# A change to a kernel

A Trainium2 kernel in Tile for eight cores. Each change is traced through the code before it is run; then its result is given, and at the end why.

## The inputs

From the reference program:

~~~python
kernel_name = 'mk_seq_preln_d1_jaxref_r4_848234'
_drawn_inputs = setup_float32
def setup_float32(seed: int=0):
    np.random.seed(seed)
    _w = jnp.asarray
    def _L0_attn_setup():
        import jax, jax.numpy as jnp
        import numpy as np
        N_EMBD = 256
        N_HEAD = 16
        HEAD_DIM = N_EMBD // N_HEAD
        LATENT_DIM = N_EMBD // 2
        B, T = (4, 512)
        key = jax.random.key(0)
        ks = jax.random.split(key, 5)
        def init(k, fan_in, fan_out):
            bound = 1.0 / np.sqrt(fan_in)
            return jax.random.uniform(k, (fan_in, fan_out), jnp.float32, -bound, bound)
        return {'x': jax.random.normal(ks[0], (B, T, N_EMBD), jnp.float32), 'Wc_down': init(ks[1], N_EMBD, LATENT_DIM), 'Wq_up': init(ks[2], LATENT_DIM, N_EMBD), 'Wkv_up': init(ks[3], LATENT_DIM, 2 * HEAD_DIM), 'Wc_proj': init(ks[4], N_EMBD, N_EMBD)}
    _L0_attn_in = _L0_attn_setup()
    def _L0_ffn_setup():
        import jax, jax.numpy as jnp
        import numpy as np
        B, S, N_EMBD = (4, 1024, 256)
        HIDDEN = 4 * N_EMBD
        M_BITS_FC = 3
        M_BITS_PROJ = 3
        BLOCK_K = 32
        def block_quant(v, m_bits, bk):
            *lead, K = v.shape
            vb = v.reshape(*lead, K // bk, bk)
            amax = jnp.max(jnp.abs(vb), axis=-1, keepdims=True)
            tiny = jnp.asarray(2.0 ** (-126), v.dtype)
            e = jnp.floor(jnp.log2(jnp.maximum(amax, tiny)))
            scale = jnp.exp2(e - m_bits)
            q = jnp.round(vb / scale) * scale
            q = vb + jax.lax.stop_gradient(q - vb)
            return q.reshape(v.shape)
        def lowprec_linear(x, w, b, m_bits, bk):
            xq = block_quant(x, m_bits, bk)
            wq = block_quant(w, m_bits, bk)
            return jnp.einsum('bsk,nk->bsn', xq, wq) + b
        key = jax.random.key(0)
        k0, k1, k2 = jax.random.split(key, 3)
        x = jax.random.normal(k0, (B, S, N_EMBD), jnp.float32)
        w_fc = jax.random.normal(k1, (HIDDEN, N_EMBD), jnp.float32) * (1.0 / np.sqrt(N_EMBD))
        b_fc = jnp.zeros((HIDDEN,), jnp.float32)
        w_proj = jax.random.normal(k2, (N_EMBD, HIDDEN), jnp.float32) * (1.0 / np.sqrt(HIDDEN))
        b_proj = jnp.zeros((N_EMBD,), jnp.float32)
        return {'x': x, 'w_fc': w_fc, 'b_fc': b_fc, 'w_proj': w_proj, 'b_proj': b_proj}
    _L0_ffn_in = _L0_ffn_setup()
    _d = {'L0_attn_x': _L0_attn_in['x'], 'L0_attn_Wc_down': _L0_attn_in['Wc_down'], 'L0_attn_Wq_up': _L0_attn_in['Wq_up'], 'L0_attn_Wkv_up': _L0_attn_in['Wkv_up'], 'L0_attn_Wc_proj': _L0_attn_in['Wc_proj'], 'L0_ffn_w_fc': _L0_ffn_in['w_fc'], 'L0_ffn_b_fc': _L0_ffn_in['b_fc'], 'L0_ffn_w_proj': _L0_ffn_in['w_proj'], 'L0_ffn_b_proj': _L0_ffn_in['b_proj']}
    _x0 = _d['L0_attn_x']
    _d['L0_attn_x'] = jax.random.normal(jax.random.fold_in(jax.random.key(0), 1), (8, 1024, 256), dtype=_x0.dtype)
    del _x0
    return _d
def setup_float32(seed=0):
    import zlib
    import numpy as np
    out = dict(_drawn_inputs(seed))
    spreads = {'L0_ffn_b_fc': (0.0, 0.1), 'L0_ffn_b_proj': (0.0, 0.1)}
    factors = {}
    for name, (base, spread) in spreads.items():
        noise = np.random.default_rng([zlib.crc32(name.encode()), seed]).standard_normal(out[name].shape)
        drawn = base * np.exp(spread * noise) if base else spread * noise
        out[name] = jnp.asarray(drawn.astype(out[name].dtype))
    for name, factor in factors.items():
        out[name] = (out[name] * factor).astype(out[name].dtype)
    return out
def setup_inputs():
    return {k: jnp.asarray(v).astype(jnp.bfloat16) for k, v in setup_float32(0).items()}
~~~

## The kernel

This version passes the check below. Lines that stand in the diff are not repeated here, as marked.

~~~python
from concourse import mybir
from concourse.masks import make_identity
F32 = mybir.dt.float32
BF = mybir.dt.bfloat16
I32 = mybir.dt.int32
# ... lines 6 to 18 stand in the diff
    x = ins["L0_attn_x"][0]
    wc, wq, wkv, wp = (ins["L0_attn_" + n] for n in ("Wc_down", "Wq_up", "Wkv_up", "Wc_proj"))
    wfc, bfc, wpr, bpr = (ins["L0_ffn_" + n] for n in ("w_fc", "b_fc", "w_proj", "b_proj"))
# ... lines 22 to 29 stand in the diff
    ):
        x_sb = cst.tile([128, NT, C], BF, name="x_sb")
        xr = x.rearrange("(i p) c -> p i c", p=128)
        nc.sync.dma_start(out=x_sb[:, 0:1], in_=xr[:, 0:1])
        wc_sb = cst.tile([128, 2, 128], BF, name="wc_sb")
        nc.scalar.dma_start(out=wc_sb[:], in_=wc[:, :].rearrange("(k p) l -> p k l", p=128))
        wq_sb = cst.tile([128, 256], BF, name="wq_sb")
        nc.scalar.dma_start(out=wq_sb[:], in_=wq[:, :])
        wkv_sb = cst.tile([128, 32], BF, name="wkv_sb")
# ... lines 39 to 249 stand in the diff
~~~

## The check

Each version is built for the chip and then run in the instruction-level simulator with its race detector on. The run must end, and the outputs must be finite and agree with the reference within bounds. A version can fail by a data race, a semaphore race, a deadlock, NaN or inf, wrong values, a read of memory that it has not written, or a refusal by the build. The simulator fills memory that was never written with NaN and refuses most reads of bytes that still belong to an earlier tile. Tile gives a tile its slot at its first write; tiles of one tag take their slots in the order in which the code first writes them, while other ready work may be reordered; a deadlock over slots is found when the kernel is built.

## Change 1, to the kernel above

~~~diff
--- before.py
+++ after.py
@@ -6,13 +6,81 @@
 ACT = mybir.ActivationFunctionType
 ALU = mybir.AluOpType
 AX = mybir.AxisListType
+ENG = mybir.EngineType
 T = 1024
 C = 256
 NT = 8
 H = 16
 HID = 1024
+LAST = NT - 1
+GELU_AT = (6, 12, 6)
 def input_shard_spec():
-    return {"L0_attn_x": (("core_a", "core_b", "hbm"), None, None)}
+    ax = ("core_a", "core_b", "hbm")
+    return {"L0_attn_x": (ax, None, None), "L0_ffn_w_fc": (ax, None), "L0_ffn_w_proj": (None, ax)}
+class Order:
+    LAT = {"PE": 200, "V": 150, "S": 170, "G": 110, "D": 0}
+    SAME = {"PE": 0, "V": 127, "S": 120, "G": 100, "D": 0}
+    def __init__(self, caps):
+        self.ops, self.caps = [], caps
+    def op(self, eng, cost, fn, deps=(), alloc=None, free=()):
+        self.ops.append((eng, cost, fn, [d for d in deps if d is not None], alloc, tuple(free)))
+        return len(self.ops) - 1
+    def run(self):
+        n = len(self.ops)
+        succ = [[] for _ in range(n)]
+        for k, o in enumerate(self.ops):
+            for d in o[3]:
+                succ[d].append(k)
+        path = [0] * n
+        for k in range(n - 1, -1, -1):
+            o = self.ops[k]
+            best = 0
+            for s in succ[k]:
+                lat = self.SAME[o[0]] if self.ops[s][0] == o[0] else self.LAT[o[0]]
+                best = max(best, lat + path[s])
+            path[k] = best + o[1]
+        left = [len(o[3]) for o in self.ops]
+        ready = [0] * n
+        free_at = {}
+        pool = dict(self.caps)
+        releases = []
+        waiting = {k for k in range(n) if left[k] == 0}
+        order, t = [], 0
+        while waiting:
+            for r in [r for r in releases if r[0] <= t]:
+                releases.remove(r)
+                pool[r[1]] += 1
+            done = False
+            for k in sorted(waiting, key=lambda k: -path[k]):
+                eng, cost, fn, deps, alloc, free = self.ops[k]
+                if ready[k] > t or (eng != "D" and free_at.get(eng, 0) > t):
+                    continue
+                if alloc and pool[alloc] == 0:
+                    continue
+                if alloc:
+                    pool[alloc] -= 1
+                end = t + cost
+                if eng != "D":
+                    free_at[eng] = end
+                for f in free:
+                    releases.append((end + (0 if eng == "PE" else self.LAT[eng]), f))
+                for s in succ[k]:
+                    lat = self.SAME[eng] if self.ops[s][0] == eng else self.LAT[eng]
+                    ready[s] = max(ready[s], end + lat)
+                    left[s] -= 1
+                    if left[s] == 0:
+                        waiting.add(s)
+                waiting.remove(k)
+                order.append(k)
+                done = True
+                break
+            if not done:
+                nxt = [ready[k] for k in waiting] + list(free_at.values()) + [r[0] for r in releases]
+                t = min(x for x in nxt if x > t)
+        self.span = max(free_at.values())
+        for k in order:
+            if self.ops[k][2]:
+                self.ops[k][2]()
 def kernel(tc, ins, outs):
     nc = tc.nc
     V, S, G, PE = nc.vector, nc.scalar, nc.gpsimd, nc.tensor
@@ -22,8 +90,8 @@
     out = outs[0]
     with (
         tc.sbuf_pool(name="const", bufs=1) as cst,
-        tc.sbuf_pool(name="work", bufs=2) as wk,
-        tc.sbuf_pool(name="prob", bufs=6) as pp,
+        tc.sbuf_pool(name="work", bufs=NT) as wk,
+        tc.sbuf_pool(name="prob", bufs=12) as pp,
         tc.psum_pool(name="big", bufs=2) as psb,
         tc.psum_pool(name="avp", bufs=1) as psa,
         tc.psum_pool(name="misc", bufs=3) as psm,
@@ -39,211 +107,352 @@
         nc.sync.dma_start(out=wkv_sb[:], in_=wkv[:, :])
         nc.sync.dma_start(out=x_sb[:, 1:4], in_=xr[:, 1:4])
         nc.sync.dma_start(out=x_sb[:, 4:8], in_=xr[:, 4:8])
+        ws_sb = cst.tile([128, 512], BF, name="ws_sb")
+        nc.sync.dma_start(out=ws_sb[:, 0:256], in_=wfc[:, :])
+        nc.sync.dma_start(out=ws_sb[:, 256:512].rearrange("p (n k) -> p n k", n=2), in_=wpr[:, :].rearrange("(n p) k -> p n k", p=128))
         wp_sb = cst.tile([128, 2, 256], BF, name="wp_sb")
-        nc.scalar.dma_start(out=wp_sb[:], in_=wp[:, :].rearrange("(k p) c -> p k c", p=128))
-        wfc_sb = cst.tile([128, 8, 256], BF, name="wfc_sb")
-        nc.sync.dma_start(out=wfc_sb[:], in_=wfc[:, :].rearrange("(n p) k -> p n k", p=128))
-        wpr_sb = cst.tile([128, 2, 1024], BF, name="wpr_sb")
-        nc.sync.dma_start(out=wpr_sb[:], in_=wpr[:, :].rearrange("(n p) k -> p n k", p=128))
-        bfc_sb = cst.tile([1, HID], BF, name="bfc_sb")
-        nc.scalar.dma_start(out=bfc_sb[:], in_=bfc[:].unsqueeze(0))
+        nc.sync.dma_start(out=wp_sb[:], in_=wp[:, :].rearrange("(k p) c -> p k c", p=128))
+        bfc_sb = cst.tile([33, 512], BF, name="bfc_sb")
+        G.memset(bfc_sb[:], 0.0)
         bpr_sb = cst.tile([128, C], BF, name="bpr_sb")
-        nc.scalar.dma_start(out=bpr_sb[:], in_=bpr[:].unsqueeze(0).to_broadcast([128, C]))
+        nc.sync.dma_start(out=bfc_sb[0:1], in_=bfc[0:512].unsqueeze(0))
+        nc.sync.dma_start(out=bfc_sb[32:33], in_=bfc[512:1024].unsqueeze(0))
+        nc.sync.dma_start(out=bpr_sb[:], in_=bpr[:].unsqueeze(0).to_broadcast([128, C]))
+        warm = cst.tile([128, 512], BF, name="warm")
+        V.memset(warm[:], 0.0)
         idn = cst.tile([128, 128], BF, name="idn")
         make_identity(nc, idn[:])
-        nidn = cst.tile([128, 128], BF, name="nidn")
-        V.tensor_scalar(nidn[:], idn[:], -1.0, None, op0=ALU.mult)
-        ones = cst.tile([1, 128], BF, name="ones")
-        V.memset(ones[:], 1.0)
-        sel = cst.tile([1, 4, 32], BF, name="sel")
-        V.memset(sel[:], 0.0)
-        V.memset(sel[:, :, 16:17], 1.0)
         wq_pad = cst.tile([128, 16, 32], BF, name="wq_pad")
         V.memset(wq_pad[:], 0.0)
-        V.tensor_copy(wq_pad[:, :, 0:16], wq_sb[:].rearrange("p (h d) -> p h d", d=16))
         wk_pad = cst.tile([128, 4, 32], BF, name="wk_pad")
         V.memset(wk_pad[:], 0.0)
-        V.tensor_copy(wk_pad[:, :, 0:16], wkv_sb[:, 0:16].unsqueeze(1).to_broadcast([128, 4, 16]))
+        ones = cst.tile([33, 128], BF, name="ones")
+        V.memset(ones[:], 1.0)
+        prm = cst.tile([128, 32, 4], BF, name="prm")
+        bfc_p = cst.tile([33, 4, 32, 4], BF, name="bfc_p")
+        mhalf = cst.tile([128, 2], F32, name="mhalf")
+        G.memset(mhalf[:], -0.5)
         qT = cst.tile([128, NT, 4, 128], BF, name="qT")
         kT = cst.tile([128, NT, 128], BF, name="kT")
-        v_ext = cst.tile([128, NT, 17], BF, name="v_ext")
+        v_ext = cst.tile([128, NT, 32], BF, name="v_ext")
+        V.memset(v_ext[:], 0.0)
         V.memset(v_ext[:, :, 16:17], 1.0)
         latT = cst.tile([128, NT, 128], BF, name="latT")
+        rcs = cst.tile([128, NT, H], F32, name="rcs")
+        st1 = cst.tile([128, NT, 6], F32, name="st1")
+        mv1 = cst.tile([128, NT, 2], F32, name="mv1")
+        rs1 = cst.tile([128, NT], F32, name="rs1")
         obuf = cst.tile([128, NT, C], BF, name="obuf")
         every = cst.tile([128, 8, NT, C], BF, name="every")
-        def rstd_of(mv, n, tag):
-            v = wk.tile([128, n], F32, name=f"v{tag}")
-            V.tensor_scalar(v[:], mv[:, :, 1], 1e-5, None, op0=ALU.add)
-            sh = wk.tile([128, n], I32, name=f"sh{tag}")
-            V.tensor_scalar(sh[:], v[:].bitcast(I32), 1, None, op0=ALU.logical_shift_right)
-            y0 = wk.tile([128, n], I32, name=f"y0{tag}")
-            V.tensor_scalar(y0[:], sh[:], -1.0, float(0x5F3759DF), op0=ALU.mult, op1=ALU.add)
-            w = y0[:].bitcast(F32)
-            for it, c in enumerate((3.0, 12.0, 768.0)):
-                t = wk.tile([128, n], F32, name=f"t{it}{tag}")
-                V.tensor_tensor(out=t[:], in0=w, in1=w, op=ALU.mult)
-                V.tensor_tensor(out=t[:], in0=t[:], in1=v[:], op=ALU.mult)
-                w2 = wk.tile([128, n], F32, name=f"w{it}{tag}")
-                V.scalar_tensor_tensor(out=w2[:], in0=t[:], scalar=c, in1=w, op0=ALU.subtract, op1=ALU.mult)
-                w = w2[:]
-            r = wk.tile([128, n], F32, name=f"r{tag}")
-            V.tensor_scalar(r[:], w, -1.0 / 8192.0, None, op0=ALU.mult)
-            return r
-        def magic(am, n, tag):
-            e = wk.tile([128, n], I32, name=f"e{tag}")
-            V.tensor_scalar(e[:], am.bitcast(I32), 0x7F800000, None, op0=ALU.bitwise_and)
-            cm = wk.tile([128, n], BF, name=f"cm{tag}")
-            V.tensor_scalar(cm[:], e[:].bitcast(F32), 2.0 ** -126, 24.0, op0=ALU.max, op1=ALU.mult)
-            return cm
-        def quantT(ps, z, cm, b0, nb):
-            for b in range(nb):
-                o = ps[:, b * 128:(b + 1) * 128]
-                PE.matmul(o, lhsT=z[:, (b0 + b) * 128:(b0 + b + 1) * 128], rhs=idn[:], start=True, stop=False, skip_group_check=True)
-                for q in range(4):
-                    PE.matmul(o[32 * q:32 * q + 32, :], lhsT=cm[:, 4 * (b0 + b) + q:4 * (b0 + b) + q + 1].to_broadcast([128, 32]),
-                              rhs=nidn[:], start=False, stop=True, skip_group_check=True, tile_position=(0, 32 * q))
-        def qkv(i):
-            st = wk.tile([128, 6], F32, name="st1")
-            V.bn_stats(out=st[:], in_=x_sb[:, i])
-            mv = wk.tile([128, 1, 2], F32, name="mv1")
-            V.bn_aggr(out=mv[:, 0], in_=st[:])
-            r = rstd_of(mv, 1, "l1")
-            xn = wk.tile([128, C], BF, name="xn")
-            V.tensor_scalar(xn[:], x_sb[:, i], mv[:, 0, 0:1], r[:], op0=ALU.subtract, op1=ALU.mult)
-            tp = psm.tile([128, 2, 128], BF, name="tp", tag="m")
-            for k in range(2):
-                PE.transpose(tp[:, k], xn[:, k * 128:(k + 1) * 128], idn[:])
-            xnT = wk.tile([128, 2, 128], BF, name="xnT")
-            V.tensor_copy(xnT[:], tp[:])
-            lp = psm.tile([128, 128], F32, name="lp", tag="m")
-            for k in range(2):
-                PE.matmul(lp[:], lhsT=wc_sb[:, k], rhs=xnT[:, k], start=(k == 0), stop=(k == 1))
-            V.tensor_copy(latT[:, i], lp[:])
-            kp = psm.tile([128, 256], F32, name="kp", tag="m")
-            PE.matmul(kp[:, 0:128], lhsT=wk_pad[:].rearrange("p g d -> p (g d)"), rhs=latT[:, i], start=True, stop=False)
-            PE.matmul(kp[:, 0:128], lhsT=sel[:].rearrange("p g d -> p (g d)"), rhs=ones[:], start=False, stop=True)
-            V.tensor_copy(kT[:, i], kp[:, 0:128])
-            vp = psm.tile([128, 16], F32, name="vp", tag="m")
-            PE.matmul(vp[:], lhsT=latT[:, i], rhs=wkv_sb[:, 16:32], start=True, stop=True)
-            V.tensor_copy(v_ext[:, i, 0:16], vp[:])
-            qp = psm.tile([128, 4, 128], F32, name="qp", tag="m")
-            for a in range(4):
-                PE.matmul(qp[:, a], lhsT=wq_pad[:, 4 * a:4 * a + 4].rearrange("p g d -> p (g d)"), rhs=latT[:, i], start=True, stop=True)
-            V.tensor_copy(qT[:, i], qp[:])
-        w1T = cst.tile([128, 2, HID], BF, name="w1T")
-        w2T = cst.tile([128, 8, C], BF, name="w2T")
-        def quant_weights():
-            for (w, nr, nk, dst) in ((wfc_sb, 8, 256, w1T), (wpr_sb, 2, 1024, w2T)):
-                nb = nk // 32
-                for r in range(nr):
-                    am = wk.tile([128, nb], F32, name=f"wam{nk}")
-                    V.tensor_reduce(am[:], w[:, r].rearrange("p (b k) -> p b k", k=32), axis=AX.X, op=ALU.max, apply_absolute_value=True)
-                    cm = magic(am[:], nb, f"w{nk}")
-                    z = wk.tile([128, nk], BF, name=f"wz{nk}")
-                    G.tensor_tensor(out=z[:].rearrange("p (b k) -> p b k", k=32), in0=w[:, r].rearrange("p (b k) -> p b k", k=32),
-                                    in1=cm[:].unsqueeze(2).to_broadcast([128, nb, 32]), op=ALU.add)
-                    for b0 in range(0, nk // 128, 4):
-                        nbk = min(4, nk // 128)
-                        ps = psm.tile([128, nbk * 128], F32, name="wps", tag="m")
-                        quantT(ps[:], z[:], cm, b0, nbk)
-                        V.tensor_copy(dst[:, b0:b0 + nbk, r * 128:(r + 1) * 128], ps[:].rearrange("p (b n) -> p b n", n=128))
-        def attn(i):
-            av = psa.tile([128, H, 17], F32, name="av")
-            first = True
-            js = [i] + list(range(i))
-            for j in js:
-                for half in range(2):
-                    sp = psb.tile([128, 2, 512], F32, name="sp", tag="b")
-                    for gb in range(2):
-                        g = 2 * half + gb
-                        PE.matmul(sp[:, gb], lhsT=kT[32 * g:32 * g + 17, j], rhs=qT[32 * g:32 * g + 17, i], start=True, stop=True,
-                                  tile_position=(32 * g, 0))
-                    p = pp.tile([128, 2, 4, 128], BF, name="p")
-                    S.activation(p[:].rearrange("p g a t -> p (g a t)"), sp[:].rearrange("p g n -> p (g n)"), ACT.Exp, scale=0.25)
-                    if j == i:
-                        pf = p[:].rearrange("p g a t -> p (g a) t")
-                        G.affine_select(out=pf, in_=pf, pattern=[[0, 8], [1, 128]], compare_op=ALU.is_ge, fill=0.0, base=0, channel_multiplier=-1)
-                    for gb in range(2):
-                        for a in range(4):
-                            h = 4 * a + 2 * half + gb
-                            PE.matmul(av[:, h], lhsT=p[:, gb, a], rhs=v_ext[:, j], start=first, stop=(j == js[-1]), skip_group_check=True)
-                            first = False
-            return av
-        def mid(i, av):
-            rc = wk.tile([128, H], F32, name="rc")
-            V.reciprocal(rc[:], av[:, :, 16])
-            y = wk.tile([128, H, 16], BF, name="y")
-            V.tensor_tensor(out=y[:], in0=av[:, :, 0:16], in1=rc[:].unsqueeze(2).to_broadcast([128, H, 16]), op=ALU.mult)
-            yf = y[:].rearrange("p h d -> p (h d)")
-            tp = psm.tile([128, 2, 128], BF, name="tpy", tag="m")
-            for k in range(2):
-                PE.transpose(tp[:, k], yf[:, k * 128:(k + 1) * 128], idn[:])
-            yT = wk.tile([128, 2, 128], BF, name="yT")
-            V.tensor_copy(yT[:], tp[:])
-            op = psm.tile([128, C], F32, name="op", tag="m")
-            for k in range(2):
-                PE.matmul(op[:], lhsT=yT[:, k], rhs=wp_sb[:, k], start=(k == 0), stop=(k == 1))
-            x1 = wk.tile([128, C], F32, name="x1", bufs=8)
-            V.tensor_tensor(out=x1[:], in0=op[:], in1=x_sb[:, i], op=ALU.add)
-            st = wk.tile([128, 6], F32, name="st2")
-            V.bn_stats(out=st[:], in_=x1[:])
-            mv = wk.tile([128, 1, 2], F32, name="mv2")
-            V.bn_aggr(out=mv[:, 0], in_=st[:])
-            r = rstd_of(mv, 1, "l2")
-            xc = wk.tile([128, C], F32, name="xc")
-            V.tensor_scalar(xc[:], x1[:], mv[:, 0, 0:1], r[:], op0=ALU.subtract, op1=ALU.mult)
-            am = wk.tile([128, 8], F32, name="am1")
-            V.tensor_reduce(am[:], xc[:].rearrange("p (b k) -> p b k", k=32), axis=AX.X, op=ALU.max, apply_absolute_value=True)
-            cm = magic(am[:], 8, "x")
-            z = wk.tile([128, C], BF, name="zx")
-            G.tensor_tensor(out=z[:].rearrange("p (b k) -> p b k", k=32), in0=xc[:].rearrange("p (b k) -> p b k", k=32),
-                            in1=cm[:].unsqueeze(2).to_broadcast([128, 8, 32]), op=ALU.add)
-            ps = psm.tile([128, 256], F32, name="xqp", tag="m")
-            quantT(ps[:], z[:], cm, 0, 2)
-            xqT = wk.tile([128, 2, 128], BF, name="xqT", bufs=8)
-            V.tensor_copy(xqT[:], ps[:].rearrange("p (k t) -> p k t", k=2))
-            x1b = wk.tile([128, C], F32, name="x1b", bufs=8)
-            G.tensor_tensor(out=x1b[:], in0=x1[:], in1=bpr_sb[:], op=ALU.add)
-            return x1b, xqT
-        def ffn(i, x1b, xqT):
-            hp = psb.tile([128, 2, 512], F32, name="hp", tag="b")
-            for nh in range(2):
-                PE.matmul(hp[:, nh], lhsT=ones[:], rhs=bfc_sb[:, nh * 512:(nh + 1) * 512], start=True, stop=False)
+        wsh = cst.tile([128, 512], BF, name="wsh")
+        wall = cst.tile([128, 8, 512], BF, name="wall")
+        sch = Order({"b": 2, "m": 3, "av": 1, "p": 12})
+        op = sch.op
+        class Box:
+            pass
+        def rstd(r, var, n, dep):
+            b = Box()
+            def add():
+                b.ve = wk.tile([128, n], F32, name="ve", padded_shape=[128, 2])
+                G.tensor_scalar(b.ve[:], var, 1e-5, None, op0=ALU.add)
+            k = op("G", 180, add, dep)
+            return op("G", 350 + 165 * n, lambda: G.tensor_tensor(out=r, in0=b.ve[:], in1=mhalf[:, 0:n], op=ALU.pow), [k])
+        def magic(b, n, dep):
+            def expo():
+                b.e = wk.tile([128, n], I32, name=f"e{n}")
+                V.tensor_scalar(b.e[:], b.am.bitcast(I32), 0x7F800000, None, op0=ALU.bitwise_and)
+            def scale():
+                b.cm = wk.tile([128, n], BF, name=f"cm{n}")
+                V.tensor_scalar(b.cm[:], b.e[:].bitcast(F32), 2.0 ** -126, 24.0, op0=ALU.max, op1=ALU.mult)
+            return op("V", 80, scale, [op("V", 80, expo, dep)])
+        def perm(t):
+            return t.rearrange("p (h k b) -> p h k b", k=32, b=4)
+        def nat(t):
+            return t.rearrange("p (h b k) -> p h k b", b=4, k=32)
+        def wide(cm, nh):
+            return cm.rearrange("p (h b) -> p h b", b=4).unsqueeze(2).to_broadcast([128, nh, 32, 4])
+        din = {0: op("D", 2050, None), 1: op("D", 3900, None), 4: op("D", 5500, None), "wc": op("D", 2600, None),
+               "wq": op("D", 3300, None), "ws": op("D", 6500, None), "c": op("D", 8500, None)}
+        kq, kk, kv = {}, {}, {}
+        pads = {}
+        def qkv(i0, n):
+            b = Box()
+            src = din[0 if i0 == 0 else 1 if i0 < 4 else 4]
+            ag = []
+            for i in range(i0, i0 + n):
+                s = op("V", 335, lambda i=i: V.bn_stats(out=st1[:, i], in_=x_sb[:, i]), [src])
+                ag.append(op("V", 75, lambda i=i: V.bn_aggr(out=mv1[:, i], in_=st1[:, i]), [s]))
+            if i0 == 0:
+                pads["q"] = op("V", 135, lambda: V.tensor_copy(wq_pad[:, :, 0:16], wq_sb[:].rearrange("p (h d) -> p h d", d=16)), [din["wq"]])
+                pads["k"] = op("V", 85, lambda: V.tensor_copy(wk_pad[:, :, 0:16], wkv_sb[:, 0:16].unsqueeze(1).to_broadcast([128, 4, 16])), [din["wq"]])
+            r = rstd(rs1[:, i0:i0 + n], mv1[:, i0:i0 + n, 1], n, ag)
+            tr = []
+            def norm(i):
+                if i == i0:
+                    b.xn = wk.tile([128, n, C], BF, name="xn", padded_shape=[128, 2, C], bufs=4)
+                V.tensor_scalar(b.xn[:, i - i0], x_sb[:, i], mv1[:, i, 0:1], rs1[:, i:i + 1], op0=ALU.subtract, op1=ALU.mult)
+            def transpose():
+                b.tp = psm.tile([128, 2, n, 128], BF, name="tp", tag="m", padded_shape=[128, 2, 4, 128])
+                for i in range(n):
+                    for k in range(2):
+                        PE.transpose(b.tp[:, k, i], b.xn[:, i, k * 128:(k + 1) * 128], idn[:])
+            def xnT():
+                b.xnT = wk.tile([128, 2, n, 128], BF, name="xnT", padded_shape=[128, 2, 2, 128], bufs=4)
+                V.tensor_copy(b.xnT[:], b.tp[:])
+            def lat():
+                b.lp = psm.tile([128, n, 128], F32, name="lp", tag="m", padded_shape=[128, 4, 128])
                 for k in range(2):
-                    PE.matmul(hp[:, nh], lhsT=xqT[:, k], rhs=w1T[:, k, nh * 512:(nh + 1) * 512], start=False, stop=(k == 1))
-            hs = wk.tile([128, HID], F32, name="hs", bufs=3)
-            S.activation(hs[:], hp[:].rearrange("p a n -> p (a n)"), ACT.Gelu)
-            am = wk.tile([128, 32], F32, name="am2")
-            hb = hs[:].rearrange("p (b k) -> p b k", k=32)
-            V.tensor_reduce(am[:], hb, axis=AX.X, op=ALU.max, apply_absolute_value=True)
-            cm = magic(am[:], 32, "h")
-            z = wk.tile([128, HID], BF, name="zh")
-            G.tensor_tensor(out=z[:].rearrange("p (b k) -> p b k", k=32), in0=hb, in1=cm[:].unsqueeze(2).to_broadcast([128, 32, 32]), op=ALU.add)
-            hqT = wk.tile([128, 8, 128], BF, name="hqT")
-            for b0 in (0, 4):
-                ps = psm.tile([128, 512], F32, name="hqp", tag="m")
-                quantT(ps[:], z[:], cm, b0, 4)
-                V.tensor_copy(hqT[:, b0:b0 + 4], ps[:].rearrange("p (k t) -> p k t", k=4))
-            fp = psm.tile([128, C], F32, name="fp", tag="m")
-            for n in range(8):
-                PE.matmul(fp[:], lhsT=hqT[:, n], rhs=w2T[:, n], start=(n == 0), stop=(n == 7))
-            V.tensor_tensor(out=obuf[:, i], in0=fp[:], in1=x1b[:], op=ALU.add)
-        qkv(0)
-        avs = {}
-        pend = []
-        for i in range(NT):
-            av = attn(i)
-            if i + 1 < NT:
-                qkv(i + 1)
-            if i == 0:
-                quant_weights()
-            pend.append((i, *mid(i, av)))
-            if i in (3, 6, 7):
-                for args in pend:
-                    ffn(*args)
-                pend = []
-        with tc.collective(replica_groups=[list(range(8))], shared_outs=[every[:]], sems=1) as cc:
-            (recv,) = cc.sems
-            cc.remote_dma_broadcast_einops(every[:].rearrange("p r i c -> p r (i c)"), obuf[:].rearrange("p i c -> p (i c)"), remote_sem=recv, repeat="R p f -> S p R f")
-            cc.wait_inc(recv, 16, acquire=[every[:]])
-        nc.sync.dma_start(out=out[:, :, :].rearrange("r (i p) c -> p r i c", p=128), in_=every[:])
+                    PE.matmul(b.lp[:].rearrange("p n t -> p (n t)"), lhsT=wc_sb[:, k], rhs=b.xnT[:, k].rearrange("p n t -> p (n t)"), start=(k == 0), stop=(k == 1))
+            def kvp():
+                b.kp = psm.tile([128, 512], F32, name="kp", tag="m")
+                PE.matmul(b.kp[:, 0:n * 128], lhsT=wk_pad[:].rearrange("p g d -> p (g d)"), rhs=latT[:, i0:i0 + n].rearrange("p n t -> p (n t)"), start=True, stop=True, skip_group_check=True)
+                for i in range(i0, i0 + n):
+                    PE.matmul(b.kp[:, 256 + 16 * (i - i0):272 + 16 * (i - i0)], lhsT=latT[:, i], rhs=wkv_sb[:, 16:32], start=False, stop=True, skip_group_check=True)
+            prev = r
+            for i in range(i0, i0 + n):
+                prev = op("V", 256, lambda i=i: norm(i), [prev])
+            t1 = op("PE", 80 + 130 * n, transpose, [prev], alloc="m")
+            t2 = op("V", 70 + 130 * n, xnT, [t1], free=["m"])
+            l1 = op("PE", 80 + 130 * n, lat, [t2, din["wc"]], alloc="m")
+            l2 = op("V", 70 + 135 * n, lambda: V.tensor_copy(latT[:, i0:i0 + n], b.lp[:]), [l1], free=["m"])
+            p1 = op("PE", 100 + 80 * n, kvp, [l2, pads["k"]], alloc="m")
+            k1 = op("V", 70 + 135 * n, lambda: V.tensor_copy(kT[:, i0:i0 + n], b.kp[:, 0:n * 128].rearrange("p (n t) -> p n t", n=n)), [p1])
+            k2 = op("V", 85, lambda: V.tensor_copy(v_ext[:, i0:i0 + n, 0:16], b.kp[:, 256:256 + 16 * n].rearrange("p (n d) -> p n d", d=16)), [k1], free=["m"])
+            for i in range(i0, i0 + n):
+                def qp(i=i):
+                    b.qp = psm.tile([128, 4, 128], F32, name="qp", tag="m")
+                    for a in range(4):
+                        PE.matmul(b.qp[:, a], lhsT=wq_pad[:, 4 * a:4 * a + 4].rearrange("p g d -> p (g d)"), rhs=latT[:, i], start=True, stop=True)
+                q1 = op("PE", 340, qp, [l2, pads["q"]] + ([k1] if i > i0 else []), alloc="m")
+                if i0 == 0:
+                    q2 = op("S", 480, lambda i=i: S.copy(qT[:, i], b.qp[:]), [q1], free=["m"])
+                else:
+                    q2 = op("V", 600, lambda i=i: V.tensor_copy(qT[:, i], b.qp[:]), [q1], free=["m"])
+                kq[i], kk[i], kv[i] = q2, k1, k2
+        def weights(cc):
+            b = Box()
+            def amax():
+                am = wk.tile([128, 16], F32, name="wam", bufs=1)
+                b.am = am[:]
+                V.tensor_reduce(am[:], ws_sb[:].rearrange("p (b k) -> p b k", k=32), axis=AX.X, op=ALU.max, apply_absolute_value=True)
+            def quant():
+                b.z = wk.tile([128, 512], BF, name="wz", bufs=1)
+                G.tensor_tensor(out=perm(b.z[:]), in0=nat(ws_sb[:]), in1=wide(b.cm[:], 4), op=ALU.add)
+            def transpose():
+                b.ps = psm.tile([128, 4, 128], BF, name="wps", tag="m", padded_shape=[128, 8, 128])
+                for k in range(4):
+                    PE.transpose(b.ps[:, k], b.z[:, k * 128:(k + 1) * 128], prm[:].rearrange("p k b -> p (k b)") if k < 2 else idn[:])
+            def send():
+                cc.remote_dma_broadcast_einops(wall[:], wsh[:], remote_sem=cc.sems[8], repeat="R p f -> S p R f")
+                cc.wait_inc(cc.sems[8], 16, acquire=[wall[:]])
+            p = op("V", 140, lambda: V.tensor_copy(prm[:], idn[:].rearrange("p (b k) -> p k b", b=4)), [din[4]])
+            m = magic(b, 16, [op("V", 600, amax, [din["ws"]])])
+            z = op("G", 1050, quant, [m])
+            z = op("V", 340, lambda: V.tensor_tensor(out=perm(b.z[:]), in0=perm(b.z[:]), in1=wide(b.cm[:], 4), op=ALU.subtract), [z])
+            t1 = op("PE", 340, transpose, [z, p], alloc="m")
+            t2 = op("V", 340, lambda: V.tensor_copy(wsh[:], b.ps[:].rearrange("p k n -> p (k n)")), [t1], free=["m"])
+            s = op("G", 100, send, [t2])
+            bb = op("G", 1020, lambda: G.tensor_copy(bfc_p[:], bfc_sb[:].rearrange("p (h b k) -> p h k b", b=4, k=32)), [din["c"], s])
+            return [op("D", 5000, None, [s]), bb]
+        ps, pr, avs, act_prev = {}, {}, {}, [None]
+        def scores(i, j, half, ncol):
+            def f():
+                sp = psb.tile([128, 2, 512], F32, name="sp", tag="b")
+                if ncol:
+                    PE.matmul(sp[:, 0, 0:ncol], lhsT=idn[:], rhs=warm[:, 0:ncol], start=True, stop=True)
+                for gb in range(2):
+                    g = 2 * half + gb
+                    PE.matmul(sp[:, gb], lhsT=kT[32 * g:32 * g + 32, j], rhs=qT[32 * g:32 * g + 32, i], start=True, stop=True,
+                              tile_position=(32 * g, 0))
+                ps[i, j, half] = sp
+            return op("PE", 330 + ncol // 2, f, [kk[j], kq[i]], alloc="b")
+        def expo(i, j, half, dep):
+            def f():
+                p = pp.tile([128, 2, 4, 128], BF, name="p")
+                S.activation(p[:].rearrange("p g a t -> p (g a t)"), ps.pop((i, j, half))[:].rearrange("p g n -> p (g n)"), ACT.Exp, scale=0.25)
+                pr[i, j, half] = p
+            def sel():
+                pf = pr[i, j, half][:].rearrange("p g a t -> p (g a) t")
+                G.affine_select(out=pf, in_=pf, pattern=[[0, 8], [1, 128]], compare_op=ALU.is_ge, fill=0.0, base=0, channel_multiplier=-1)
+            k = op("S", 925, f, [dep, act_prev[0]], alloc="p", free=["b"])
+            act_prev[0] = k
+            return op("G", 1040, sel, [k]) if i == j else k
+        def attend(i, j, deps, first, last):
+            def f():
+                if first:
+                    avs[i] = psa.tile([128, 512], F32, name="av")
+                for g in range(4):
+                    PE.matmul(avs[i][32 * g:32 * g + 32], lhsT=v_ext[:, j], rhs=pr[i, j, g // 2][:, g % 2].rearrange("p a t -> p (a t)"),
+                              start=first, stop=last, tile_position=(0, 32 * g), skip_group_check=True)
+            return op("PE", 330, f, deps + [kv[j]], alloc="av" if first else None, free=["p", "p"])
+        x1bs, xqTs, kx = {}, {}, {}
+        def mid(i, dep):
+            b = Box()
+            fast = i == LAST
+            def yu():
+                b.yu = wk.tile([128, 4, 128], BF, name="yu")
+                V.tensor_copy(b.yu[:].rearrange("p a t -> p (a t)"), avs[i][:])
+            def back():
+                b.yp = psm.tile([128, 16, 32], BF, name="yp", tag="m", padded_shape=[128, 32, 32])
+                for a in range(4):
+                    PE.transpose(b.yp[:, 4 * a:4 * a + 4].rearrange("p g m -> p (g m)"), b.yu[:, a], idn[:])
+            def y():
+                b.y = wk.tile([128, H, 16], BF, name="y")
+                V.tensor_tensor(out=b.y[:], in0=b.yp[:, :, 0:16], in1=rcs[:, i].unsqueeze(2).to_broadcast([128, H, 16]), op=ALU.mult)
+            def flip():
+                yf = b.y[:].rearrange("p h d -> p (h d)")
+                b.tp = psm.tile([128, 2, 128], BF, name="tpy", tag="m", padded_shape=[128, 8, 128])
+                for k in range(2):
+                    PE.transpose(b.tp[:, k], yf[:, k * 128:(k + 1) * 128], idn[:])
+            def yT():
+                b.yT = wk.tile([128, 2, 128], BF, name="yT")
+                V.tensor_copy(b.yT[:], b.tp[:])
+            def proj():
+                b.op = psm.tile([128, C], F32, name="op", tag="m", padded_shape=[128, 512])
+                for k in range(2):
+                    PE.matmul(b.op[:], lhsT=b.yT[:, k], rhs=wp_sb[:, k], start=(k == 0), stop=(k == 1))
+            def x1():
+                b.x1 = wk.tile([128, C], F32, name="x1")
+                V.tensor_tensor(out=b.x1[:], in0=b.op[:], in1=x_sb[:, i], op=ALU.add)
+            def x1b():
+                x1bs[i] = wk.tile([128, C], F32, name="x1b")
+                G.tensor_tensor(out=x1bs[i][:], in0=b.x1[:], in1=bpr_sb[:], op=ALU.add)
+            def stats():
+                b.st = wk.tile([128, 6], F32, name="st2")
+                V.bn_stats(out=b.st[:], in_=b.x1[:])
+            b.mv = wk.tile([128, 2], F32, name="mv2")
+            b.r = wk.tile([128, 1], F32, name="r2")
+            def xc():
+                b.xc = wk.tile([128, C], F32, name="xc")
+                V.tensor_scalar(b.xc[:], b.x1[:], b.mv[:, 0:1], b.r[:], op0=ALU.subtract, op1=ALU.mult)
+            def amax():
+                am = wk.tile([128, 8], F32, name="am1")
+                b.am = am[:]
+                V.tensor_reduce(am[:], b.xc[:].rearrange("p (b k) -> p b k", k=32), axis=AX.X, op=ALU.max, apply_absolute_value=True)
+            def quant():
+                b.z = wk.tile([128, C], BF, name="zx")
+                (V if fast else G).tensor_tensor(out=perm(b.z[:]), in0=nat(b.xc[:]), in1=wide(b.cm[:], 2), op=ALU.add)
+            def turn():
+                b.ps = psm.tile([128, 2, 128], BF, name="xqp", tag="m", padded_shape=[128, 8, 128])
+                for k in range(2):
+                    PE.transpose(b.ps[:, k], b.z[:, k * 128:(k + 1) * 128], idn[:])
+            def xqT():
+                xqTs[i] = wk.tile([128, 2, 128], BF, name="xqT")
+                V.tensor_copy(xqTs[i][:], b.ps[:])
+            k = op("V", 600, yu, [dep], free=["av"])
+            k = op("PE", 340, back, [k], alloc="m")
+            k = op("V", 165, lambda: V.reciprocal(rcs[:, i], b.yp[:, :, 16]), [k])
+            k = op("V", 335, y, [k], free=["m"])
+            k = op("PE", 200, flip, [k], alloc="m")
+            k = op("V", 200, yT, [k], free=["m"])
+            k = op("PE", 330, proj, [k], alloc="m")
+            k1 = op("V", 335, x1, [k, din["c"]], free=["m"])
+            k = op("V", 335, stats, [k1])
+            k = op("V", 75, lambda: V.bn_aggr(out=b.mv[:], in_=b.st[:]), [k])
+            k = rstd(b.r[:], b.mv[:, 1:2], 1, [k])
+            kx1[i] = op("G", 620, x1b, [k1])
+            k = op("V", 325, xc, [k])
+            k = op("V", 335, amax, [k])
+            k = magic(b, 8, [k])
+            k = op("V", 335, quant, [k]) if fast else op("G", 620, quant, [k])
+            k = op("V", 200, lambda: V.tensor_tensor(out=perm(b.z[:]), in0=perm(b.z[:]), in1=wide(b.cm[:], 2), op=ALU.subtract), [k])
+            k = op("PE", 200, turn, [k], alloc="m")
+            kx[i] = op("V", 200, xqT, [k], free=["m"])
+        kx1 = {}
+        def ffn(i, kw, cc, load):
+            b = Box()
+            parts = 2 if i == LAST else 1
+            n = HID // parts
+            nh = n // 128
+            bf = bfc_p[:].rearrange("p h k b -> p (h k b)")
+            def ffn1(nhs, first):
+                if first:
+                    b.hp = psb.tile([128, 2, 512], F32, name="hp", tag="b")
+                for q in nhs:
+                    PE.matmul(b.hp[:, q], lhsT=ones[32 * q:32 * q + 1], rhs=bf[32 * q:32 * q + 1], start=True, stop=False, tile_position=(32 * q, 0))
+                for q in nhs:
+                    for k in range(2):
+                        PE.matmul(b.hp[:, q], lhsT=xqTs[i][:, k], rhs=wall[:, q * 4:(q + 1) * 4, k * 128:(k + 1) * 128], start=False, stop=(k == 1))
+            def gelu(q):
+                if q == 0:
+                    b.hs = wk.tile([128, HID], F32, name="hs")
+                    b.z = wk.tile([128, HID], BF, name="zh")
+                    b.hqT = wk.tile([128, 8, 128], BF, name="hqT")
+                w = slice(q * n, (q + 1) * n)
+                S.activation(b.hs[:, w], b.hp[:].rearrange("p a n -> p (a n)")[:, w], ACT.Gelu)
+            if parts == 1:
+                f = [op("PE", 330 + 1100, lambda: ffn1((0, 1), True), [kx[i]] + kw, alloc="b")]
+            else:
+                f = [op("PE", 850, lambda: ffn1((0,), True), [kx[i]] + kw, alloc="b")]
+                f.append(op("PE", 850, lambda: ffn1((1,), False), [f[0]]))
+            fp = None
+            for q in range(parts):
+                g = op("S", 70 + 853 // parts + (1283 if load and q == 0 else 0), lambda q=q: gelu(q), [f[q], act_prev[0]], free=["b"] if q == parts - 1 else [])
+                act_prev[0] = g
+                w = slice(q * n, (q + 1) * n)
+                d = Box()
+                def amax(d=d, w=w):
+                    am = wk.tile([128, 4 * nh], F32, name=f"am{4 * nh}")
+                    d.am = am[:]
+                    V.tensor_reduce(d.am.rearrange("p (h b) -> p h b", b=4), b.hs[:, w].rearrange("p (h k b) -> p h b k", k=32, b=4), axis=AX.X, op=ALU.max, apply_absolute_value=True)
+                def quant(eng, d=d, w=w):
+                    eng.tensor_tensor(out=perm(b.z[:, w]), in0=perm(b.hs[:, w]), in1=wide(d.cm[:], nh), op=ALU.add)
+                def sub(d=d, w=w):
+                    V.tensor_tensor(out=perm(b.z[:, w]), in0=perm(b.z[:, w]), in1=wide(d.cm[:], nh), op=ALU.subtract)
+                def turn(d=d, q=q):
+                    d.ps = psm.tile([128, nh, 128], BF, name="hqp", tag="m", padded_shape=[128, 8, 128])
+                    for m in range(nh):
+                        PE.transpose(d.ps[:, m], b.z[:, q * n + m * 128:q * n + (m + 1) * 128], idn[:])
+                def hqT(eng, d=d, q=q):
+                    (eng.copy if eng is S else eng.tensor_copy)(b.hqT[:, q * nh:(q + 1) * nh], d.ps[:])
+                def ffn2(q=q):
+                    if q == 0:
+                        b.fp = psm.tile([128, C], F32, name="fp", tag="m", padded_shape=[128, 512])
+                    for m in range(q * nh, (q + 1) * nh):
+                        PE.matmul(b.fp[:], lhsT=b.hqT[:, m], rhs=wall[:, m, 256:512], start=(m == 0), stop=(m == 7))
+                k = op("V", 68 + 1066 // parts, amax, [g])
+                k = magic(d, 4 * nh, [k])
+                if parts == 1:
+                    k = op("G", 2080, lambda quant=quant: quant(G), [k])
+                else:
+                    k = op("V", 600, lambda quant=quant: quant(V), [k])
+                k = op("V", 68 + 534 // parts, sub, [k])
+                k = op("PE", 60 + 560 // parts, turn, [k], alloc="m")
+                if parts == 1:
+                    k = op("V", 600, lambda hqT=hqT: hqT(V), [k], free=["m"])
+                else:
+                    k = op("S", 480, lambda hqT=hqT: hqT(S), [k, act_prev[0] if q else None], free=["m"])
+                fp = op("PE", 60 + 1100 // parts, ffn2, [k, fp], alloc="m" if q == 0 else None)
+            def add():
+                V.tensor_tensor(out=obuf[:, i], in0=b.fp[:], in1=x1bs[i][:], op=ALU.add)
+            def send():
+                cc.remote_dma_broadcast_einops(every[:, :, i], obuf[:, i], remote_sem=cc.sems[i], repeat="R p f -> S p R f")
+                cc.wait_inc(cc.sems[i], 16, acquire=[every[:, :, i]])
+                nc.sync.dma_start(out=out[:, i * 128:(i + 1) * 128, :].rearrange("r p c -> p r c"), in_=every[:, :, i])
+            k = op("V", 335, add, [fp, kx1[i]], free=["m"])
+            k = op("G", 100, send, [k])
+            op("D", 5500, None, [k])
+        with (
+            tc.collective(replica_groups=[list(range(8))], shared_outs=[every[:], wall[:]], sems=9) as cc,
+            tc.manual_schedule(engines={ENG.PE, ENG.Activation, ENG.DVE, ENG.Pool}),
+        ):
+            for i0, n in ((0, 1), (1, 1), (2, 2), (4, 2), (6, 2)):
+                qkv(i0, n)
+            kw = weights(cc)
+            for i in range(NT):
+                order = [i] + list(range(i))
+                ready = {}
+                for c, (j, half) in enumerate((j, h) for j in order for h in range(2)):
+                    if (i, c) == GELU_AT[:2]:
+                        for g in range(GELU_AT[2]):
+                            ffn(g, kw, cc, g == 0)
+                    ready[j, half] = expo(i, j, half, scores(i, j, half, 64))
+                first = None
+                js = list(range(i)) + [i]
+                for j in js:
+                    k = attend(i, j, [ready[j, 0], ready[j, 1], first], j == js[0], j == js[-1])
+                    first = k
+                mid(i, first)
+            for g in range(GELU_AT[2], NT):
+                ffn(g, kw, cc, g == GELU_AT[2])
+            sch.run()
~~~

### Trace

1. The diff, in its order.
- `ENG`, `LAST`, `GELU_AT`; the shard spec now also splits `w_fc` by rows and `w_proj` by columns.
- `Order`: a list scheduler in Python with caps b=2, m=3, av=1, p=12.
- Pools: `work` has bufs 8, `prob` has 12. PSUM pools unchanged: 2×2 + 1 + 3 banks.
- Constants: `ws_sb`, `bfc_sb` [33,512], `warm`, `prm`, `bfc_p`, `mhalf`, 32-wide `v_ext`, `wsh`, `wall`.
- `qkv` is grouped 1,1,2,2,2. `weights` quantizes one shard and broadcasts it on sem 8.
- Scores use 32 rows; attention gives transposed output; `mid` and `ffn` are permuted; tile 7 runs the FFN in halves.
- There are nine semaphores, with one broadcast and one output DMA per tile, under a manual schedule.

2. Shapes of the shards. `wfc` is [128,256] and fills `ws_sb[:, 0:256]`. `wpr` is [256,128] and becomes [128,2,128] in the other half. Both fit.

3. Does the hidden order agree on both sides? `prm[:, k, b]` is column 32b+k of the identity, so position 4k+b of a `w_fc` block holds row 32b+k. `bfc_p` copies `(h b k)` to `h k b`, the same order. `hs` therefore comes out permuted, and `amax` reduces over k for each b, which is the original block of 32. The `w_proj` shard is stored through `perm(z)`, so its transposed partitions have that same order. The C contraction is permuted by `perm` in both `zx` and `wz`. All sums match.

4. Rounding. 24·2^e in bf16 lies in [16,32)·2^e and has spacing 2^(e-3), which is the required scale. The add rounds and the following subtract is exact. Multiplying out the reference gives the same quantized values.

5. PSUM bits. In `kvp` the first matmul has `start=True`, which clears the bank; the value matmuls at columns 256 and up use `start=False` on clear bits and overwrite, as the Trainium skill's PSUM page states. In `attend`, group g writes partitions 32g..32g+31 with `start=first`; the zero regions are separate quadrants. M is 32, and columns 17..31 of `v_ext` are zeros from the memset. The warming matmul writes `sp[:, 0, 0:64]` and the score with `start=True` then replaces it.

6. Do row tiles share a bank? The score pair g=0,1 writes banks 0 and 1 of `sp`; the bias rows 0 and 32 write `hp` banks 0 and 1. The later K=128 matmuls overlap those row groups and cannot run beside them. No bank is shared by two concurrent row tiles.

7. Is `b.qp` overwritten before its copy when n=2? `qp` for i0+1 depends on k1, not on the copy of i0. Paths: q1(i0) is 340+200+600+150+score; p1 reaches the same score by 260+200+340+150. So q1(i0) goes to PE before p1, and its copy becomes ready before k1 and has the longer path (600 against 340). The copy thus precedes k1, and k1 precedes the second `qp`. The added `[k1] if i > i0` closes this.

8. Can the two `b` slots be held by scores behind a Gelu? Activations are chained by `act_prev`, and six `ffn` calls enter at (6,12). Scores 12 and 13 could take both slots if `hp` were not ready. Before that point stand 42 + 12 exponentials, about 50 µs; the weights need roughly 10 to 20 µs, and `kx[5]` has twelve exponentials (11 µs) after its scores for a chain of about 8 to 10 µs. The Gelu matmuls are then ready with longer paths. The margin is finite, but the modelled numbers hold.

9. Slots of `work`. Per-tile tags have eight tiles in eight slots, so no reuse. `xn` and `xnT` serve five groups with four slots; group five waits for the transpose and the `lat` matmuls of group one, much earlier on PE. `ve` has thirteen uses and `e16` three, in succession.

10. SBUF bytes. Constants: 12872 through `mhalf`, 13600 from `qT` to `rs1`, 46080 for `obuf`, `every`, `wsh`, `wall`; together 72552. `prob`: 12×2048 = 24576. `work`: `hs`, `zh`, `hqT` 65536; `x1`, `x1b`, `xc`, `yu` 32768; `xqT`, `zx`, `y`, `yT` 16384; `xn`, `xnT` 8192; `wz` 1024; small tags about 5000. The total is about 226000. The Trainium skill's SBUF page gives 229376 active bytes, and about 212992 after the scratch for software descriptor rings. The sum fits the former and exceeds the latter by about 13000. The visible `dma_start` calls go through sync or scalar; whether the collective keeps the scratch is not printed. This stays the open risk.

11. Operands. GpSimd touches only SBUF: `pow`, adds, `affine_select`, memsets, the copy into `bfc_p` and the broadcasts. PSUM reads are by V and S, and each V instruction has one PSUM input. Transposes write bf16 tiles in pairs, dense. First reads: `bfc_sb` has its memset and rows before `bfc_p`; rows 1..31 are zeros.

12. Semaphores. Tile i uses `cc.sems[i]`, the weights use 8; each is used once and waited for at 16 with `acquire`. Slices of `every` are never reused, and the out DMA follows the wait. No other increment can meet a wait.

13. Weighing. Arithmetic, ordering and bits close. The riskiest new access is the shared `b.qp`, closed by the `[k1]` dependency. The space total is the one candidate for failure: certain if the scratch is reserved, absent if all 224 KiB count. The trims `bufs=4` and `bufs=1` keep the sum just below 224 KiB. The forecast is a pass, with a build refusal over space as the alternative.

Verdict before the run: it passes the check (chance of passing: 60 in 100).

### Result

The version was refused by the build.

~~~text
ValueError: Not enough space for pool "prob" with 24 kb per partition, max_allocated=0 in MemoryType.SB. There was 10.40625 kb per partition left
Pool allocated at kernel.py:108
~~~

## Trying a fix

Step 10 found this fault. "prob" needs 24 kb (12 × 2048 bytes); the pools before it leave 10.40625 kb, so 13920 bytes are missing. In `gelu`, `zh` and `hqT` take 16384 bytes each, yet every `hqT` half is written only after `turn` has read that half of `z`.

~~~diff
--- before.py
+++ after.py
@@ -377,6 +377,6 @@
                 if q == 0:
                     b.hs = wk.tile([128, HID], F32, name="hs")
-                    b.z = wk.tile([128, HID], BF, name="zh")
                     b.hqT = wk.tile([128, 8, 128], BF, name="hqT")
+                    b.z = b.hqT[:].rearrange("p m t -> p (m t)")
                 w = slice(q * n, (q + 1) * n)
                 S.activation(b.hs[:, w], b.hp[:].rearrange("p a n -> p (a n)")[:, w], ACT.Gelu)
~~~

Sharing the bytes frees 8 × 2048 = 16384, so 27040 remain for the 24576 of "prob", with 2464 over. Half q of `z` and of `hqT` covers the same 512 elements, and the copy already depends on the transposes, so no new order or slot wait arises. The pool sizes and the caps of `Order` stay matched. The risk lies in space that the collective may take and in faults behind the first refusal, since the scheduled body had not yet been built. Chance of passing: 66 in 100.

The patched version passed the check.

The pass confirms that the missing bytes were the fault and that sharing one tile supplies them; on a chip the patched version was not run. The patch cures the fault and keeps every slot count of the change. It gives up only separate room for `z` and `hqT`. "Half q" describes tile 7; for tiles 0 to 6 one `turn` reads all 1024 elements before one copy overwrites them.

## Why change 1 failed

The tags of all SBUF pools open at the same time, each times its slots, must fit together in about 208 KiB per partition, which the Trainium skill's SBUF page gives as usable on trn2: 224 KiB active less 16 KiB of DMA-descriptor scratch. Before the change, `work` held two slots for most tags and `prob` six tiles, 12288 bytes. The change raised them to `bufs=NT` and `bufs=12`.

On a chip. The build refuses this version, so no program exists and nothing reaches a chip.

The trace in hindsight. Step 10 did the right sum and then left it open: "The sum fits the former and exceeds the latter by about 13000." The mistake was to treat the scratch as conditional on whether the collective keeps it. The SBUF page subtracts it without a condition on which queue a kernel uses, so the sum already settled a refusal.

Step 13 then noted that `bufs=4` and `bufs=1` keep the sum just below 224 KiB. That is true of the sum, but it does not make 224 KiB the limit.

Step 13 also overstates `[k1]`: it orders the second `qp` after the `kT` copy, not after the `qT` copy that reads `b.qp`. That order also needs the modelled path lengths of step 7, which put the first `qT` copy before k1. The patched version keeps those lines and passed.

To carry over. When a change raises an SBUF pool's `bufs`, multiply the largest tile of every tag by the tag's slots, add all SBUF pools open at the same time, and compare with the 208 KiB per partition that the SBUF skill page calls usable on trn2, not with the 224 KiB that are active.
